# A change to a kernel

A Trainium2 kernel in raw Bass. Each change is traced through the code before it is run; then its result is given, and at the end why.

## The inputs

From the reference program:

~~~python
kernel_name = 'mk_gnn_preln_d1_gnn_r8_2806d4'
_drawn_inputs = setup_inputs
def setup_inputs(seed: int=0):
    np.random.seed(seed)
    _w = jnp.asarray
    def _rec_inputs():
        import jax
        import jax.numpy as jnp
        _gk = jax.random.key(seed)
        x = -0.000202 + 1 * jax.random.normal(jax.random.fold_in(_gk, 1), (12500, 64), jnp.float32)
        src = jax.random.randint(jax.random.fold_in(_gk, 2), (400000,), 0, 12500, jnp.int32)
        dst = jax.random.randint(jax.random.fold_in(_gk, 3), (400000,), 0, 12500, jnp.int32)
        _o = jnp.argsort(dst, stable=True)
        src = src[_o]
        dst = dst[_o]
        return (x, src, dst)
    x, src, dst = _rec_inputs()
    def _L0_gnn_setup():
        import jax, jax.numpy as jnp
        import numpy as np
        N_NODES = 12500
        N_EDGES = 200000
        IN_CH = 64
        OUT_CH = 64
        key = jax.random.key(seed)
        k1, k2, k3, k4 = jax.random.split(key, 4)
        x = jax.random.normal(k1, (N_NODES, IN_CH), dtype=jnp.float32)
        edge_index = jax.random.randint(k2, (2, N_EDGES), 0, N_NODES, dtype=jnp.int64)
        W1 = jax.random.normal(k3, (2 * IN_CH, OUT_CH), dtype=jnp.float32) * (1.0 / np.sqrt(2 * IN_CH))
        b1 = jnp.zeros((OUT_CH,), dtype=jnp.float32)
        W2 = jax.random.normal(k4, (OUT_CH, OUT_CH), dtype=jnp.float32) * (1.0 / np.sqrt(OUT_CH))
        b2 = jnp.zeros((OUT_CH,), dtype=jnp.float32)
        return {'x': x, 'edge_index': edge_index, 'W1': W1, 'b1': b1, 'W2': W2, 'b2': b2}
    _L0_gnn_all = _L0_gnn_setup()
    _L0_gnn_in = {k: v for k, v in _L0_gnn_all.items() if k in ('W1', 'b1', 'W2', 'b2')}
    del _L0_gnn_all
    return {'x': x, 'src': src, 'dst': dst, 'L0_gnn_W1': _L0_gnn_in['W1'], 'L0_gnn_b1': _L0_gnn_in['b1'], 'L0_gnn_W2': _L0_gnn_in['W2'], 'L0_gnn_b2': _L0_gnn_in['b2']}
def setup_inputs(seed=0):
    import zlib
    import numpy as np
    out = dict(_drawn_inputs(seed))
    spreads = {'L0_gnn_b1': (0.0, 0.1), 'L0_gnn_b2': (0.0, 0.1)}
    factors = {}
    for name, (base, spread) in spreads.items():
        noise = np.random.default_rng([zlib.crc32(name.encode()), seed]).standard_normal(out[name].shape)
        drawn = base * np.exp(spread * noise) if base else spread * noise
        out[name] = jnp.asarray(drawn.astype(out[name].dtype))
    for name, factor in factors.items():
        out[name] = (out[name] * factor).astype(out[name].dtype)
    return out
~~~

## The kernel

This version passes the check below. Parts that the changes do not touch are left out, as marked.

~~~python
from contextlib import ExitStack
import concourse.bass as bass
from concourse import mybir
F32 = mybir.dt.float32
BF16 = mybir.dt.bfloat16
FP16 = mybir.dt.float16
I32 = mybir.dt.int32
ALU = mybir.AluOpType
ACT = mybir.ActivationFunctionType
AX_X = mybir.AxisListType.X
FLT_MAX = 3.4028234663852886e38
EPS = 1e-5
P = 128
def edge_conv(nc, x, src, dst, W1, b1, W2, b2, out):
    N, C = x.shape
    E = src.shape[0]
    TILES = E // P
    CHUNK = 12
    RING = 26
    ITERS = TILES // (CHUNK * RING)
    CHUNKS = ITERS * RING
    TAIL = TILES - CHUNKS * CHUNK
    assert E == P * TILES and 0 < TAIL <= 8 and TAIL % 2 == 1
    W = CHUNK * C
    GROUP = 8
    GROUPS = (CHUNK + GROUP - 1) // GROUP
    NP = 125
    NJ = N // NP
    assert NP * NJ == N
    PIECES, PJ = 5, NJ // 5
    BLOCK = 320
    SAMPLES = E // BLOCK
    SCOLS = SAMPLES // NP
    assert SCOLS * NP == SAMPLES
    BLK_RING = 23
    BATCH = 10
    SEARCHES = NJ + 1
    AE_RING = 2
    KEEP = RING // 2
    SQUARES_AT, BLOCKS_AT = RING - 15, RING - 13
    assert RING % AE_RING == 0 and RING % 2 == 0 and BLK_RING * BLOCK <= 13 * W
    ZW, ZREP = 1250, 2
    ZEROS = TILES * C // (ZW * ZREP)
    OUT_OF_RANGE = float(1 << 22)
    OCTET = 8
    PAGES = -(-N // (OCTET * P))
    PARTS = 3
    QUARTER = 32
    assert N - (PAGES - 1) * OCTET * P <= OCTET * QUARTER and PARTS * QUARTER <= P
    KEYS_AHEAD, MATCH_AHEAD, PICK_AHEAD, CHOOSE_AHEAD = 4, 3, 2, 1
    FREE = 2
    GATHERED = CHUNK - 1
    PAGES_FIRST = PAGES // 2 + 1
    with ExitStack() as ctx:
        def sb(name, shape, dt=F32):
            return ctx.enter_context(nc.sbuf_tensor(name, shape, dt))
        def psum(name, shape, dt=F32):
            return ctx.enter_context(nc.psum_tensor(name, shape, dt))
        def sem(name):
            return ctx.enter_context(nc.semaphore(name))
        a_table = nc.dram_tensor("a_table", [N, C], F32).ap()
        b_table = nc.dram_tensor("b_table", [N, C], F32).ap()
        a_edges = nc.dram_tensor("a_edges", [E, C], F32).ap()
        states = nc.dram_tensor("states", [E, C], F32).ap()
        rows = sb("rows", [P, RING, W])
        a_fill = sb("a_fill", [P, AE_RING, W])
        state = sb("state", [P, 2, W])
        zt = sb("zt", [P, GROUPS, 512])
        src_idx = sb("src_idx", [P, RING, CHUNK], I32)
        same = sb("same", [P, TILES + CHUNK])
        keep = sb("keep", [P, KEEP, 2, CHUNK])
        dst_all = sb("dst_all", [P, TILES + 1], I32)
        shared = sb("shared", [P, PAGES * PARTS * OCTET * C // 2])
        xs = shared[:, 0:NJ * C].rearrange("p (j c) -> p j c", c=C)
        table = shared[:, :].bitcast(BF16).rearrange("p (g t w) -> p g t w", t=PARTS, w=OCTET * C)
        page = a_fill[:, :, :].rearrange("p s w -> p (s w)")[:, 0:2 * OCTET * C].rearrange(
            "p (s w) -> p s w", s=2)
        a_rows = sb("a_rows", [P, NJ, C])
        squares = rows[:, SQUARES_AT:SQUARES_AT + 2, :].rearrange("p s w -> p (s w)")[:, 0:PJ * C]
        ht = sb("ht", [P, 2, 256])
        blocks = rows[:, BLOCKS_AT:, :].rearrange("p s w -> p (s w)").bitcast(I32)[:, 0:BLK_RING * BLOCK].rearrange(
            "p (s k) -> p s k", k=BLOCK)
# ... lines 83 to 128 left out
        key_is = dst_all[:, 0:PAGES * P].bitcast(BF16).rearrange(
            "p (s g e) -> p s g e", s=2, e=P)
        behind = dst_all[:, PAGES * P:PAGES * P + P + OCTET * C + RING * OCTET]
        key_diag = behind[:, 0:P].bitcast(FP16).rearrange("p (s e) -> p s e", s=2)
        masked = behind[:, P:P + OCTET * C].bitcast(F32).rearrange(
# ... lines 134 to 167 left out
        ht_ps = sem("ht_ps")
        ht_ready = sem("ht_ready")
        ab_ps = sem("ab_ps")
        a_ready = sem("a_ready")
        b_ready = sem("b_ready")
        w1_ready = sem("w1_ready")
        b_stored = sem("b_stored")
        a_stored = sem("a_stored")
        scatter_ready = sem("scatter_ready")
        a_scattered = sem("a_scattered")
        lane_idx_ready = sem("lane_idx_ready")
        first_count = sem("first_count")
        fill_init = sem("fill_init")
        diag_ready = sem("diag_ready")
        caps_ps = sem("caps_ps")
        caps_ready = sem("caps_ready")
        same_ready = sem("same_ready")
        src_first = sem("src_first")
        chunk_open = sem("chunk_open")
        src_loaded = [sem(f"src_loaded{s}") for s in range(RING // 2)]
        gathered = [sem(f"gathered{s}") for s in range(RING)]
        a_loaded = [sem(f"a_loaded{s}") for s in range(AE_RING)]
        a_free = sem("a_free")
        keep_ready = sem("keep_ready")
        z_ready = sem("z_ready")
# ... lines 193 to 215 left out
        picked = sem("picked")
        chosen = sem("chosen")
        bits_split = sem("bits_split")
        bits_converted = sem("bits_converted")
# ... lines 220 to 222 left out
        out_nodes = out.rearrange("(p j) c -> p j c", p=NP)
        a_nodes = a_table.rearrange("(p j) c -> p j c", p=NP)
        b_nodes = b_table.rearrange("(p j) c -> p j c", p=NP)
        src_lanes = src.rearrange("(p t) -> p t", p=P)
        dst_lanes = dst.rearrange("(p t) -> p t", p=P)
        dst_blocks = dst.rearrange("(b k) -> b k", k=BLOCK)
        a_lanes = a_edges.rearrange("(p t) c -> p (t c)", p=P)
        state_lanes = states.rearrange("(p t) c -> p (t c)", p=P)
        def at(index, column):
            return bass.IndirectOffsetOnAxis(ap=index[:, column:column + 1], axis=0)
        def pairs(tiles):
            return [(k, min(2, tiles - k)) for k in range(0, tiles, 2)]
        def groups(tiles):
            return [(g, min(GROUP, tiles - g * GROUP)) for g in range((tiles + GROUP - 1) // GROUP)]
        block = ctx.enter_context(nc.Block())
        @block.sync
        def _(sp):
# ... lines 240 to 249 left out
            sp.dma_start(src_idx[:, :, :].rearrange("p r k -> p (r k)"),
                         src_lanes[:, 0:RING * CHUNK]).then_inc(src_first, 16)
            sp.dma_start(dst_all[:, 1:], dst_lanes).then_inc(dst_loaded, 16)
            zero_row = state[:, :, :].rearrange("p s w -> p (s w)")[:, 0:ZW].rearrange(
                "p (r w) -> p r w", r=1).to_broadcast((P, ZREP, ZW))
            sp.wait_ge(zero_row_set, 1)
            store_b = {9 + 2 * q: q for q in range(PIECES)}
            def clear(z, half, turn):
                if turn is not None:
                    sp.wait_ge(zeros_stored[half], turn)
                sp.dma_start(a_lanes[:, bass.ds(z * ZW * ZREP, ZW * ZREP)].rearrange("p (r w) -> p r w", w=ZW),
                             zero_row).then_inc(zeros_stored[half], 16)
            def load_page(g):
# ... lines 263 to 267 left out
                first_row = g * OCTET * P
                full = min(P, (N - first_row) // OCTET)
                part = b_table[first_row:first_row + full * OCTET, :].rearrange("(l e) c -> l (e c)", e=OCTET)
                rest = (N - first_row) % OCTET if full < P else 0
                for top in range(0, PARTS * QUARTER, QUARTER) if g == PAGES - 1 else (0,):
                    sp.dma_start(page[top:top + full, g % 2, :], part).then_inc(page_loaded[g % 2], 16)
                    if rest:
                        sp.dma_start(page[top + full:top + full + 1, g % 2, 0:rest * C],
                                     b_table[N - rest:N, :].rearrange("(o e) c -> o (e c)", o=1)
                                     ).then_inc(page_loaded[g % 2], 16)
            BUSY = 18
            for z in range(BUSY):
                clear(z, z % 2, 16 * (z // 2) if z >= 2 else None)
                if z in store_b:
                    q = store_b[z]
# ... lines 283 to 292 left out
            for k in range(RING // 2):
                sp.sem_inc(src_loaded[k], 32)
            for half in range(2):
                sp.wait_ge(zeros_stored[half], 16 * ZEROS // 2)
            sp.wait_ge(a_scattered, 16 * NJ)
            sp.wait_ge(page_part, PAGES * PARTS)
            sp.wait_ge(bits_split, KEYS_AHEAD)
            def load_a(c, k, tiles=CHUNK):
                sp.wait_ge(a_free, c + 1)
                sp.dma_start(a_fill[:, k % AE_RING, 0:tiles * C],
                             a_lanes[:, bass.ds(c * W, tiles * C)]).then_inc(a_loaded[k % AE_RING], 16)
            with sp.Fori(0, ITERS - 1) as i:
                for k in range(RING):
                    load_a(i * RING + k, k)
                    sp.wait_ge(gathered[k], (i + 1) * 16 * GATHERED)
                    sp.dma_start(src_idx[:, k, :], src_lanes[:, bass.ds((i * RING + RING + k) * CHUNK, CHUNK)]
                                 ).then_inc(src_loaded[k // 2], 16)
            for k in range(RING):
                load_a((ITERS - 1) * RING + k, k)
                if k == 0:
                    sp.wait_ge(gathered[0], ITERS * 16 * GATHERED)
                    sp.dma_start(src_idx[:, 0, 0:TAIL], src_lanes[:, CHUNKS * CHUNK:TILES]
                                 ).then_inc(src_loaded[0], 16)
                    sp.sem_inc(src_loaded[0], 16)
                    sp.sem_inc(src_loaded[1], 32)
            load_a(CHUNKS, RING, TAIL)
            sp.wait_ge(picked, CHUNKS + PICK_AHEAD + FREE)
            sp.wait_ge(head_stored, 16)
            sp.dma_start(xs[0:NP, :, :], x_nodes).then_inc(x_again, 16)
            for g in range(NJ // BATCH):
                sp.wait_ge(out_ready, g + 1)
                sp.dma_start(out_nodes[:, g * BATCH:(g + 1) * BATCH, :],
                             a_rows[0:NP, g * BATCH:(g + 1) * BATCH, :]).then_inc(out_stored, 16)
            sp.wait_ge(out_stored, 16 * (NJ // BATCH))
        @block.gpsimd
        def _(pool):
            nc.gpsimd.iota(rank_i[:, :], pattern=[[1, P + 1]], base=0, channel_multiplier=0).then_inc(pool_ranks, 1)
            nc.gpsimd.iota(page_i[:, :], pattern=[[P, PAGES]], base=0, channel_multiplier=1).then_inc(pool_ranks, 1)
            nc.gpsimd.iota(nid_i[0:NP, :], pattern=[[1, SEARCHES]], base=0, channel_multiplier=NJ).then_inc(pool_const, 1)
            nc.gpsimd.memset(ones[:, :], 1.0).then_inc(pool_step, 1)
            nc.gpsimd.memset(ident[:, :], 0.0).then_inc(pool_step, 1)
            nc.gpsimd.iota(lane_i[:, 0:1], pattern=[[0, 1]], base=-1, channel_multiplier=TILES).then_inc(pool_const, 1)
            pool.wait_ge(pool_step, 2)
            nc.gpsimd.affine_select(out=ident[:, :], in_=ident[:, :], compare_op=ALU.not_equal, fill=1.0, base=0,
                                    pattern=[[-1, P]], channel_multiplier=1).then_inc(pool_const, 1)
            def gather_chunk(slot, tiles=GATHERED):
                for t in range(tiles):
                    nc.gpsimd.indirect_dma_start(
                        out=rows[:, slot, t * C:(t + 1) * C], out_offset=None,
                        in_=b_table, in_offset=at(src_idx[:, slot, :], t)).then_inc(gathered[slot], 16)
            def search(a, b):
                for j in range(a, min(b, SEARCHES)):
                    if j >= BLK_RING:
                        pool.wait_ge(blk_used, j - BLK_RING + 1)
                    nc.gpsimd.indirect_dma_start(
                        out=blocks[0:NP, j % BLK_RING, :], out_offset=None,
                        in_=dst_blocks, in_offset=at(blk_idx[0:NP, :], j)).then_inc(blk_loaded[j % BLK_RING], 16)
            pool.wait_ge(blk_ready, 1)
            search(0, SEARCHES)
            pool.wait_ge(src_first, 16)
            pool.wait_ge(b_stored, 16 * PIECES)
            for c in range(RING - 1):
                if c == BLOCKS_AT:
                    pool.wait_ge(blk_used, SEARCHES)
                gather_chunk(c)
            pool.wait_ge(scatter_ready, 1)
            for half in range(2):
                pool.wait_ge(zeros_stored[half], 16 * ZEROS // 2)
            def scatter_a(a, b):
                for j in range(a, b):
                    nc.gpsimd.indirect_dma_start(
                        out=a_edges, out_offset=at(first_idx[0:NP, :], j), in_=a_rows[0:NP, j, :], in_offset=None,
                        bounds_check=E - 1, oob_is_err=False).then_inc(a_scattered, 16)
            scatter_a(0, BATCH)
            pool.wait_ge(lane_idx_ready, 1)
            pool.wait_ge(a_stored, 16)
            nc.gpsimd.indirect_dma_start(
                out=a_fill[:, AE_RING - 1, W - C:W], out_offset=None,
                in_=a_table, in_offset=at(dst_all[:, :], 1)).then_inc(fill_init, 16)
            scatter_a(BATCH, NJ)
            gather_chunk(RING - 1)
            with pool.Fori(1, ITERS) as i:
                for k in range(RING):
                    pool.wait_ge(z_turned, (i * RING + k - RING + 1) * GROUPS)
                    pool.wait_ge(src_loaded[k // 2], (i + 1) * 32)
                    pool.sem_inc(chunk_open, 1)
                    gather_chunk(k)
            pool.wait_ge(z_turned, (CHUNKS - RING + 1) * GROUPS)
            pool.wait_ge(src_loaded[0], (ITERS + 1) * 32)
            gather_chunk(0, TAIL)
            pool.wait_ge(state_stored[0], 16 * (CHUNKS // 2 + 2))
            pool.wait_ge(state_stored[1], 16 * (CHUNKS // 2 + 1))
            nc.gpsimd.indirect_dma_start(
                out=head[:, :], out_offset=None, in_=states, in_offset=at(lane_i, 1)).then_inc(head_loaded, 16)
            pool.wait_ge(head_ready, 1)
            nc.gpsimd.indirect_dma_start(
                out=states, out_offset=at(lane_i, 1), in_=head_new[:, :], in_offset=None).then_inc(head_stored, 16)
            pool.wait_ge(head_stored, 16)
            pool.wait_ge(maxima_preset, 1)
            for j in range(NJ):
                nc.gpsimd.indirect_dma_start(
                    out=a_rows[0:NP, j, :], out_offset=None, in_=states, in_offset=at(last_idx[0:NP, :], j),
                    bounds_check=E - 1, oob_is_err=False).then_inc(maxima[j // BATCH], 16)
        @block.scalar
        def _(act):
            act.dma_start(smp_i[0:NP, :], dst_blocks[:, 0:1].rearrange("(p m) o -> p (m o)", p=NP),
                          allow_slow_non_contiguous=True).then_inc(samples_loaded, 16)
            act.dma_start(dst_all[1:P, 0:1], dst_lanes[0:P - 1, TILES - 1:TILES],
                          allow_slow_non_contiguous=True).then_inc(dst_loaded, 16)
            for h in range(2):
# ... lines 403 to 405 left out
            def count_blocks(until):
                for j in range(counted[0], until):
                    act.wait_ge(blk_loaded[j % BLK_RING], 16 * (j // BLK_RING + 1))
                    if j >= 2:
                        act.wait_ge(blk_used, j - 1)
                    nc.scalar.activation(junk_act[0:NP, j % 2 * BLOCK:(j % 2 + 1) * BLOCK], blocks[0:NP, j % BLK_RING, :],
                                         ACT.Sign, scale=-1.0, bias=nid_half[0:NP, j:j + 1],
                                         accum_out=below[0:NP, j:j + 1]).then_inc(blk_used, 1)
                counted[0] = until
            def square(q):
                act.wait_ge(centred, q + 1)
                if q >= 1:
                    act.wait_ge(var_ready, q)
                nc.scalar.activation(squares[0:NP, :], xs[0:NP, q * PJ:(q + 1) * PJ, :].rearrange("p j c -> p (j c)"),
                                     ACT.Square).then_inc(squared, 1)
            def deviation(q):
                act.wait_ge(var_ready, q + 1)
                nc.scalar.activation(stat[0:NP, q, 3, :], stat[0:NP, q, 2, :], ACT.Sqrt, scale=1.0 / C,
                                     bias=eps[0:NP, :]).then_inc(sd_ready, 1)
            def evacuate(g):
                if g < NJ // 4:
                    act.wait_ge(ht_ps, g + 1)
                    if g >= 2:
                        act.wait_ge(ab_ps, g - 1)
                    nc.scalar.activation(ht[:, g % 2, 0:2 * NP], ps_t[:, g % 2, 0:2 * NP], ACT.Relu).then_inc(ht_ready, 1)
                if g >= 1:
                    act.wait_ge(a_ready, g)
                    nc.scalar.activation(xs[0:NP, 4 * (g - 1):4 * g, :],
                                         ps_m[0:NP, (g - 1) % 2, :].rearrange("p (j w) -> p j w", j=4)[:, :, C:2 * C],
                                         ACT.Copy).then_inc(b_ready, 1)
# ... lines 436 to 447 left out
            act.wait_ge(lane_idx_ready, 1)
            nc.scalar.activation(junk_act[:, 0:TILES], dst_all[:, 1:], ACT.Sign, scale=-1.0, bias=lane[:, 0:1],
                                 accum_out=lane[:, 1:2]).then_inc(first_count, 1)
            def flags(c, k, tiles=CHUNK):
                now = same[:, bass.ds(c * CHUNK, CHUNK)]
                nc.scalar.activation(keep[:, k % KEEP, 0, :], now, ACT.Relu)
                nc.scalar.activation(keep[:, k % KEEP, 1, :], now, ACT.Copy, scale=FLT_MAX).then_inc(keep_ready, 1)
            def spread_keys(c, k):
                act.wait_ge(bits_split, c + 1)
                act.wait_ge(octets_marked, c - 1 + FREE)
                nc.scalar.activation(key_octet[:, k % 2, :], key_bits[:, k % 2, :], ACT.Copy).then_inc(bits_converted, 1)
                act.wait_ge(bits_converted, c + 1)
                act.wait_ge(keys_turned, c - 1 + FREE)
                nc.scalar.activation(key_diag[:, k % 2, :], ident_h[:, :], ACT.Copy,
                                     scale=key_octet[:, k % 2, 0:1]).then_inc(keys_spread, 1)
            def mask(c, k):
                act.wait_ge(picked, c + 1 + FREE)
                act.wait_ge(octets_marked, c + 1 + FREE)
                act.wait_ge(chosen, c + FREE)
                for o in range(OCTET):
                    last = nc.scalar.activation(masked[:, o, :], ps_g[:, k % 2, o * C:(o + 1) * C], ACT.Copy,
                                                scale=octet_is[:, k % RING, o:o + 1])
                last.then_inc(octet_masked, 1)
            def step(c, k, tiles=CHUNK):
                if tiles == CHUNK:
                    flags(c + 1, k + 1)
                    spread_keys(c + KEYS_AHEAD, k + KEYS_AHEAD)
                for g, n in groups(tiles):
                    act.wait_ge(z_turned, c * GROUPS + g + 1)
                    full = n // 2 * P
                    last = nc.scalar.activation(zt[:, g, 0:full], ps_t[:, g, 0:full], ACT.Relu)
                    if n % 2:
                        last = nc.scalar.activation(zt[0:C, g, full:full + P], ps_t[0:C, g, full:full + P], ACT.Relu)
                    last.then_inc(relu_done, 1)
                if tiles == CHUNK:
                    mask(c + CHOOSE_AHEAD, k + CHOOSE_AHEAD)
                act.wait_ge(max_step, c * CHUNK + tiles + 1)
                act.dma_start(state_lanes[:, bass.ds(c * W, tiles * C)], state[:, k % 2, 0:tiles * C]
                              ).then_inc(state_stored[k % 2], 16)
            for g in range(PAGES):
# ... lines 488 to 491 left out
                if g == 0:
                    act.wait_ge(b_stored, 16 * PIECES)
                for t in range(PARTS):
                    if t >= 1:
                        act.wait_ge(page_left, 1 + g * (PARTS - 1) + t)
                    nc.scalar.activation(table[:, g, t, :], page[:, g % 2, :], ACT.Copy).then_inc(page_part, 1)
            act.wait_ge(page_part, PAGES * PARTS)
            for t in range(1, PARTS):
                quarter = slice(t * QUARTER, (t + 1) * QUARTER)
                nc.scalar.activation(table[quarter, PAGES - 1, 0, :], table[quarter, PAGES - 1, t, :],
                                     ACT.Copy).then_inc(table_ready, 1)
            act.wait_ge(same_ready, 1)
            flags(0, 0)
            for half in range(2):
                act.sem_inc(state_stored[half], 16)
            act.sem_inc(octet_masked, FREE)
            act.sem_inc(keys_spread, FREE)
            for c in range(-KEYS_AHEAD, 0):
                spread_keys(c + KEYS_AHEAD, c + KEYS_AHEAD)
            mask(0, 0)
            act.wait_ge(a_scattered, 16 * NJ)
            nc.scalar.activation(a_rows[0:NP, :, :], b2_rows[0:NP, :].rearrange("p (o c) -> p o c", o=1)
                                 .to_broadcast((NP, NJ, C)), ACT.Copy, scale=-1.0).then_inc(maxima_preset, 1)
            with act.Fori(0, ITERS) as i:
                for k in range(RING):
                    step(i * RING + k, k)
            step(CHUNKS, 0, TAIL)
            act.wait_ge(state_stored[0], 16 * (CHUNKS // 2 + 2))
            act.wait_ge(state_stored[1], 16 * (CHUNKS // 2 + 1))
        @block.tensor
        def _(pe):
            pe.wait_ge(samples_marked, 1)
# ... lines 524 to 529 left out
            def turn_h(g):
                if 4 * g % PJ == 0:
                    pe.wait_ge(h_ready, 4 * g // PJ + 1)
                if g >= 2:
                    pe.wait_ge(ht_ready, g - 1)
                for a in range(2):
                    last = nc.tensor.transpose(ps_t[:, g % 2, a * NP:(a + 1) * NP],
                                               xs[0:NP, 4 * g + 2 * a:4 * g + 2 * a + 2, :].rearrange("p j c -> p (j c)"),
                                               ident[0:NP, 0:NP])
                last.then_inc(ht_ps, 1)
            def products(g):
                pe.wait_ge(ht_ready, g + 1)
                if g >= 2:
                    pe.wait_ge(a_ready, g - 1)
                    pe.wait_ge(b_ready, g - 1)
                for a in range(2):
                    last = nc.tensor.matmul(ps_m[0:NP, g % 2, a * 2 * P:(a + 1) * 2 * P], ht[:, g % 2, a * NP:(a + 1) * NP],
                                            w1_diag[:, :, :, :].rearrange("p h w n -> p (h w n)"), start=True, stop=True)
                last.then_inc(ab_ps, 1)
# ... lines 549 to 563 left out
            def turn_keys(c, k):
                pe.wait_ge(keys_spread, c + 1 + FREE)
                pe.wait_ge(keys_matched, c - 1 + FREE)
                nc.tensor.matmul(ps_k[k % 2], ones_h[:, :], key_diag[:, k % 2, :], start=True, stop=True).then_inc(keys_turned, 1)
            def pick(c, k, pages):
                half = k % 2
                if pages[0] == 0:
                    pe.wait_ge(keys_matched, c + 1 + FREE)
                    pe.wait_ge(octet_masked, c - 1 + FREE)
                for g in pages:
                    for t in range(PARTS if g < PAGES - 1 else 1):
                        last = nc.tensor.matmul(ps_g[:, half, :], key_is[:, half, g, :], table[:, g, t, :],
                                                start=(g, t) == (0, 0), stop=g == PAGES - 1)
                if pages[-1] == PAGES - 1:
                    last.then_inc(picked, 1)
            def step(c, k, tiles=CHUNK):
                whole = tiles == CHUNK
                for g, n in groups(tiles):
                    pe.wait_ge(z_ready, c * GROUPS + g + 1)
                    for a, m in pairs(n):
                        t = g * GROUP + a
                        last = nc.tensor.transpose(ps_t[0:m * C, g, a * C:a * C + P],
                                                   rows[:, k, t * C:(t + m) * C], ident[:, :])
                    last.then_inc(z_turned, 1)
                if whole:
                    pick(c + PICK_AHEAD, k + PICK_AHEAD, range(PAGES_FIRST))
                for g, n in groups(tiles):
                    pe.wait_ge(relu_done, c * GROUPS + g + 1)
                    for a, m in pairs(n):
                        last = nc.tensor.matmul(ps_m[:, g, a * C:(a + m) * C], zt[0:m * C, g, a * C:a * C + P],
                                                w2_pair[0:m * C, 0:m * C], start=True, stop=True)
                    last.then_inc(messages, 1)
                if whole:
                    turn_keys(c + KEYS_AHEAD, k + KEYS_AHEAD)
                    pick(c + PICK_AHEAD, k + PICK_AHEAD, range(PAGES_FIRST, PAGES))
# ... lines 599 to 609 left out
            step(CHUNKS, 0, TAIL)
            pe.wait_ge(max_step, CHUNKS * CHUNK + TAIL + 1)
            nc.tensor.transpose(ps_s[0:C, P:2 * P], state[:, 0, (TAIL - 1) * C:TAIL * C], ident[:, :]).then_inc(last_turned, 1)
            pe.wait_ge(carry_ready, 1)
            nc.tensor.transpose(ps_s[:, 2 * P:2 * P + C], carry_cap[:, :], ident[0:C, 0:C]).then_inc(carry_turned, 1)
        @block.vector
        def _(dve):
            steps = [0]
            def link(instruction):
                steps[0] += 1
                instruction.then_inc(dve_step, 1)
                dve.wait_ge(dve_step, steps[0])
# ... lines 622 to 647 left out
            dve.wait_ge(pool_const, 3)
            nc.vector.tensor_scalar(nid_half[0:NP, :], nid_i[0:NP, :], -0.5, None, ALU.add).then_inc(consts_set, 1)
            dve.wait_ge(samples_counted, 1)
            link(nc.vector.tensor_scalar(blk[0:NP, :], ps_s[0:NP, 0:SEARCHES], -1.0, 0.0, ALU.add, ALU.max))
# ... lines 652 to 658 left out
            def piece(q):
                return xs[0:NP, q * PJ:(q + 1) * PJ, :]
            def spread(values):
                return values.rearrange("p (j o) -> p j o", o=1).to_broadcast((NP, PJ, C))
            def centre(q):
                dve.wait_ge(x_loaded[q], 16)
                s = stat[0:NP, q, :, :]
                link(nc.vector.tensor_reduce(s[:, 0, :], piece(q), AX_X, ALU.add))
                link(nc.vector.tensor_scalar(s[:, 1, :], s[:, 0, :], 1.0 / C, None, ALU.mult))
                nc.vector.tensor_tensor(piece(q), piece(q), spread(s[:, 1, :]), ALU.subtract).then_inc(centred, 1)
            def scale(q):
                s = stat[0:NP, q, :, :]
                dve.wait_ge(squared, q + 1)
                nc.vector.tensor_reduce(s[:, 2, :], squares[0:NP, :].rearrange("p (j c) -> p j c", c=C),
                                        AX_X, ALU.add).then_inc(var_ready, 1)
                dve.wait_ge(sd_ready, q + 1)
                link(nc.vector.reciprocal(s[:, 4, :], s[:, 3, :]))
                nc.vector.tensor_tensor(piece(q), piece(q), spread(s[:, 4, :]), ALU.mult).then_inc(h_ready, 1)
# ... lines 677 to 681 left out
            def lanes():
                dve.wait_ge(dst_loaded, 32)
                nc.vector.tensor_scalar(lane[:, 0:1], dst_all[:, 1:2], 0.5, None, ALU.add).then_inc(lane_idx_ready, 1)
                link(nc.vector.tensor_tensor(same[:, 0:TILES], dst_all[:, 1:], dst_all[:, 0:TILES], ALU.is_equal))
                link(nc.vector.tensor_tensor(lane[:, 2:3], dst_all[:, 1:2], dst_all[:, TILES:TILES + 1], ALU.is_equal))
                link(nc.vector.tensor_tensor(lane[:, 3:4], lane[:, 2:3], same[:, 0:1], ALU.mult))
                dve.wait_ge(pool_const, 3)
                nc.vector.tensor_scalar(diag[:, 0, :], ident[:, :], same[:, 0:1], None, ALU.mult)
                nc.vector.tensor_scalar(diag[:, 1, :], ident[:, :], lane[:, 3:4], None, ALU.mult).then_inc(diag_ready, 1)
                dve.wait_ge(diag_ready, 1)
                nc.vector.tensor_scalar(same[:, 0:TILES], same[:, 0:TILES], 2.0, -1.0, ALU.mult, ALU.add).then_inc(same_ready, 1)
                dve.wait_ge(caps_ps, 1)
                link(nc.vector.tensor_scalar(caps[:, :, :].rearrange("p f q -> p (f q)"), ps_s[0:C, 0:2 * P],
                                             2.0, -1.0, ALU.mult, ALU.add))
                link(nc.vector.tensor_scalar(caps[:, :, :], caps[:, :, :], FLT_MAX, None, ALU.mult))
            for g in range(NJ // 4):
                dve.wait_ge(ab_ps, g + 1)
                nc.vector.tensor_tensor(a_rows[0:NP, 4 * g:4 * g + 4, :],
                                        ps_m[0:NP, g % 2, :].rearrange("p (j w) -> p j w", j=4)[:, :, 0:C],
                                        b1_rows[0:NP, :].rearrange("p (o c) -> p o c", o=1).to_broadcast((NP, 4, C)),
                                        ALU.add).then_inc(a_ready, 1)
            lanes()
            dve.wait_ge(blk_used, SEARCHES)
            link(nc.vector.tensor_scalar(below[0:NP, :], below[0:NP, :], 0.5, BLOCK / 2.0, ALU.mult, ALU.add))
            link(nc.vector.scalar_tensor_tensor(first[0:NP, :], blk[0:NP, :], float(BLOCK), below[0:NP, :], ALU.mult, ALU.add))
            link(nc.vector.tensor_tensor(empty[0:NP, :], first[0:NP, 0:NJ], first[0:NP, 1:SEARCHES], ALU.is_equal))
            nc.vector.scalar_tensor_tensor(first_idx[0:NP, :], empty[0:NP, :], OUT_OF_RANGE, first[0:NP, 0:NJ],
                                           ALU.mult, ALU.add).then_inc(scatter_ready, 1)
            link(nc.vector.tensor_scalar(tmp_n[0:NP, :], first[0:NP, 1:SEARCHES], -1.0, 0.0, ALU.add, ALU.max))
            nc.vector.scalar_tensor_tensor(last_idx[0:NP, :], empty[0:NP, :], OUT_OF_RANGE, tmp_n[0:NP, :],
                                           ALU.mult, ALU.add)
            dve.wait_ge(first_count, 1)
            link(nc.vector.tensor_scalar(lane[:, 4:5], lane[:, 1:2], float(TILES), 0.5, ALU.add, ALU.mult))
            link(nc.vector.tensor_copy(lane[:, 5:6], lane_i[:, 0:1]))
            nc.vector.tensor_tensor(lane_i[:, 1:2], lane[:, 4:5], lane[:, 5:6], ALU.add).then_inc(caps_ready, 1)
            nc.vector.tensor_copy(ident_h[:, :], ident[:, :])
            link(nc.vector.tensor_copy(page_keys[:, :], page_i[:, :]))
            for t in range(1, PARTS):
                quarter = page_keys[t * QUARTER:(t + 1) * QUARTER, PAGES - 1:PAGES]
                nc.vector.tensor_scalar(quarter, quarter, -float(t * QUARTER), None, ALU.add)
            nc.vector.tensor_copy(octets[:, :], rank[:, 0:OCTET]).then_inc(picks_set, 1)
            for g in range(PAGES):
                for t in range(PARTS - 1):
                    dve.wait_ge(page_part, g * PARTS + t + 1)
                    nc.vector.tensor_tensor(page[:, g % 2, :], page[:, g % 2, :], table[:, g, t, :],
                                            ALU.subtract).then_inc(page_left, 1)
            for half in range(2):
                dve.wait_ge(zeros_stored[half], 16 * ZEROS // 2)
            nc.vector.memset(state[:, 1, W - C:W], -FLT_MAX).then_inc(a_free, AE_RING - 1)
            dve.wait_ge(fill_init, 16)
            dve.wait_ge(a_free, AE_RING - 1)
            dve.wait_ge(picks_set, 1)
            dve.sem_inc(max_step, 1)
            dve.sem_inc(octets_marked, FREE)
            dve.sem_inc(keys_matched, FREE)
            dve.sem_inc(chosen, FREE)
            dve.wait_ge(src_first, 16)
            def fill_ready(c, k, i):
                slot = k % AE_RING
                dve.wait_ge(a_loaded[slot], (i * (RING // AE_RING) + k // AE_RING + 1) * 16)
                dve.wait_ge(keep_ready, c + 1)
            def fill(c, k, t):
                slot = k % AE_RING
                if t == 0:
                    before = a_fill[:, (slot - 1) % AE_RING, W - C:W]
                else:
                    before = a_fill[:, slot, (t - 1) * C:t * C]
                    dve.wait_ge(fill_step, c * CHUNK + t)
                if t == 1:
                    dve.sem_inc(a_free, 1)
                here = a_fill[:, slot, t * C:(t + 1) * C]
                nc.vector.scalar_tensor_tensor(here, before, keep[:, k % KEEP, 0, t:t + 1], here,
                                               ALU.mult, ALU.add).then_inc(fill_step, 1)
            def add(c, k, i, tiles=CHUNK):
                dve.wait_ge(fill_step, (c + 1) * CHUNK)
                if tiles == CHUNK:
                    dve.wait_ge(gathered[k], (i + 1) * 16 * GATHERED)
                    dve.wait_ge(chosen, c + 1 + FREE)
                else:
                    dve.wait_ge(gathered[k], (ITERS * GATHERED + tiles) * 16)
                for g, n in groups(tiles):
                    part = slice(g * GROUP * C, (g * GROUP + n) * C)
                    nc.vector.tensor_tensor(rows[:, k, part], rows[:, k, part], a_fill[:, k % AE_RING, part],
                                            ALU.add).then_inc(z_ready, 1)
            def maximum(c, k, t):
                half = k % 2
                g, r = divmod(t, GROUP)
                if r == 0:
                    dve.wait_ge(messages, c * GROUPS + g + 1)
                if t == 0:
                    before = state[:, 1 - half, W - C:W]
                else:
                    before = state[:, half, (t - 1) * C:t * C]
                dve.wait_ge(max_step, c * CHUNK + t + 1)
                nc.vector.scalar_tensor_tensor(state[:, half, t * C:(t + 1) * C], before,
                                               keep[:, k % KEEP, 1, t:t + 1], ps_m[:, g, r * C:(r + 1) * C],
                                               ALU.min, ALU.max).then_inc(max_step, 1)
            def split_src(c, k, i):
                column = src_idx[:, k, CHUNK - 1:CHUNK]
                dve.wait_ge(src_loaded[k // 2], (i + 1) * 32)
                dve.wait_ge(keys_spread, c - 1 + FREE)
                nc.vector.tensor_scalar(key_bits[:, k % 2, 0:1], column, 3, None, ALU.logical_shift_right)
                nc.vector.tensor_scalar(key_bits[:, k % 2, 1:2], column, OCTET - 1, None,
                                        ALU.bitwise_and).then_inc(bits_split, 1)
            def mark_octets(c, k):
                dve.wait_ge(bits_converted, c + 1)
                nc.vector.tensor_scalar(octet_is[:, k, :], octets[:, :], key_octet[:, k % 2, 1:2], None,
                                        ALU.is_equal).then_inc(octets_marked, 1)
            def match_keys(c, k):
                half = k % 2
                dve.wait_ge(keys_turned, c + 1 + FREE)
                dve.wait_ge(picked, c - 1 + FREE)
                nc.vector.tensor_tensor(
                    key_is[:, half, :, :],
                    ps_k[half].rearrange("p (o e) -> p o e", o=1).to_broadcast((P, PAGES, P)),
                    page_keys[:, :].rearrange("p (g o) -> p g o", o=1).to_broadcast((P, PAGES, P)),
                    ALU.is_equal).then_inc(keys_matched, 1)
            def choose(c, k):
                dve.wait_ge(octet_masked, c + 1 + FREE)
                nc.vector.tensor_reduce(rows[:, k, W - C:W], masked[:, :, :].rearrange("p o c -> p c o"),
                                        AX_X, ALU.add).then_inc(chosen, 1)
            def prepare_picks(c, k, i, match=True):
                def ahead(chunks):
                    return c + chunks, (k + chunks) % RING
                split_src(*ahead(KEYS_AHEAD), i + (k + KEYS_AHEAD) // RING)
                if match:
                    match_keys(*ahead(MATCH_AHEAD))
                mark_octets(*ahead(KEYS_AHEAD))
            for c in range(-KEYS_AHEAD, 0):
                prepare_picks(c, c, 0, match=c >= -MATCH_AHEAD)
            choose(0, 0)
            LEAD = 2
            fill_ready(0, 0, 0)
            for t in range(CHUNK):
                fill(0, 0, t)
            with dve.Fori(0, ITERS) as i:
                for k in range(RING):
                    c = i * RING + k
                    add(c, k, i)
                    prepare_picks(c, k, i)
                    fill_ready(c + 1, (k + 1) % RING, i + (k + 1) // RING)
                    dve.wait_ge(state_stored[k % 2], (i * (RING // 2) + k // 2 + 1) * 16)
                    for t in range(CHUNK + LEAD):
                        if t == CHUNK - 2:
                            choose(c + CHOOSE_AHEAD, (k + CHOOSE_AHEAD) % RING)
                        if t < CHUNK:
                            fill(c + 1, (k + 1) % RING, t)
                        if t >= LEAD:
                            maximum(c, k, t - LEAD)
            add(CHUNKS, 0, ITERS, TAIL)
            dve.wait_ge(state_stored[0], (ITERS * (RING // 2) + 1) * 16)
            for t in range(TAIL):
                maximum(CHUNKS, 0, t)
            dve.wait_ge(last_turned, 1)
            nc.vector.memset(carry[:, 0:1], -FLT_MAX)
            link(nc.vector.tensor_tensor_scan(carry[:, 1:P], caps[:, 1, 0:P - 1], ps_s[0:C, P:2 * P - 1], -FLT_MAX,
                                              ALU.min, ALU.max))
            nc.vector.tensor_tensor(carry_cap[:, :], carry[:, :], caps[:, 0, :], ALU.min).then_inc(carry_ready, 1)
            dve.wait_ge(carry_turned, 1)
            dve.wait_ge(head_loaded, 16)
            nc.vector.tensor_tensor(head_new[:, :], head[:, :], ps_s[:, 2 * P:2 * P + C], ALU.max).then_inc(head_ready, 1)
            dve.wait_ge(x_again, 16)
            for g in range(NJ // BATCH):
                dve.wait_ge(maxima[g], 16 * BATCH)
                part = a_rows[0:NP, g * BATCH:(g + 1) * BATCH, :]
                link(nc.vector.tensor_tensor(part, part, b2_rows[0:NP, :].rearrange("p (o c) -> p o c", o=1)
                                             .to_broadcast((NP, BATCH, C)), ALU.add))
                nc.vector.tensor_tensor(part, part, xs[0:NP, g * BATCH:(g + 1) * BATCH, :], ALU.add).then_inc(out_ready, 1)
_INS = ["x", "src", "dst", "L0_gnn_W1", "L0_gnn_b1", "L0_gnn_W2", "L0_gnn_b2"]
def kernel(**inputs):
# ... lines 852 to 857 left out
    for name in _INS:
        a = _np.ascontiguousarray(inputs[name])
        arrays[f"in_{name}_dram"] = a
        args.append(nc.dram_tensor(f"in_{name}_dram", a.shape, _mybir.dt.from_np(a.dtype), kind="ExternalInput").ap())
    shape = arrays["in_x_dram"].shape
    args.append(nc.dram_tensor("out_dram", shape, _mybir.dt.float32, kind="ExternalOutput").ap())
# ... lines 864 to 867 left out
~~~

## The check

Each version is built for the chip and then run in the instruction-level simulator with its race detector on. The run must end, and the outputs must be finite and agree with the reference within bounds. A version can fail by a data race, a semaphore race, a deadlock, NaN or inf, wrong values, a read of memory that it has not written, or a refusal by the build. The simulator fills memory that was never written with NaN and refuses most reads of bytes that still belong to an earlier tile.

## Change 1, to the kernel above

~~~diff
--- before.py
+++ after.py
@@ -47,9 +47,10 @@
     PARTS = 3
     QUARTER = 32
     assert N - (PAGES - 1) * OCTET * P <= OCTET * QUARTER and PARTS * QUARTER <= P
-    KEYS_AHEAD, MATCH_AHEAD, PICK_AHEAD, CHOOSE_AHEAD = 4, 3, 2, 1
+    KEYS_AHEAD, MATCH_AHEAD, PICK_AHEAD, CHOOSE_AHEAD = 5, 4, 3, 2
     FREE = 2
     GATHERED = CHUNK - 1
+    FILL_AHEAD = 3
     PAGES_FIRST = PAGES // 2 + 1
     with ExitStack() as ctx:
         def sb(name, shape, dt=F32):
@@ -67,7 +68,7 @@
         state = sb("state", [P, 2, W])
         zt = sb("zt", [P, GROUPS, 512])
         src_idx = sb("src_idx", [P, RING, CHUNK], I32)
-        same = sb("same", [P, TILES + CHUNK])
+        same = sb("same", [P, TILES + (FILL_AHEAD + 1) * CHUNK])
         keep = sb("keep", [P, KEEP, 2, CHUNK])
         dst_all = sb("dst_all", [P, TILES + 1], I32)
         shared = sb("shared", [P, PAGES * PARTS * OCTET * C // 2])
@@ -177,7 +178,7 @@
         a_scattered = sem("a_scattered")
         lane_idx_ready = sem("lane_idx_ready")
         first_count = sem("first_count")
-        fill_init = sem("fill_init")
+        ends_gathered = sem("ends_gathered")
         diag_ready = sem("diag_ready")
         caps_ps = sem("caps_ps")
         caps_ready = sem("caps_ready")
@@ -314,8 +315,10 @@
                     sp.dma_start(src_idx[:, 0, 0:TAIL], src_lanes[:, CHUNKS * CHUNK:TILES]
                                  ).then_inc(src_loaded[0], 16)
                     sp.sem_inc(src_loaded[0], 16)
-                    sp.sem_inc(src_loaded[1], 32)
+                    for ahead in range(1, -(-KEYS_AHEAD // 2)):
+                        sp.sem_inc(src_loaded[ahead], 32)
             load_a(CHUNKS, RING, TAIL)
+            sp.sem_inc(a_loaded[(CHUNKS + 1) % AE_RING], 16)
             sp.wait_ge(picked, CHUNKS + PICK_AHEAD + FREE)
             sp.wait_ge(head_stored, 16)
             sp.dma_start(xs[0:NP, :, :], x_nodes).then_inc(x_again, 16)
@@ -335,11 +338,11 @@
             pool.wait_ge(pool_step, 2)
             nc.gpsimd.affine_select(out=ident[:, :], in_=ident[:, :], compare_op=ALU.not_equal, fill=1.0, base=0,
                                     pattern=[[-1, P]], channel_multiplier=1).then_inc(pool_const, 1)
-            def gather_chunk(slot, tiles=GATHERED):
+            def gather_chunk(slot, tiles=GATHERED, done=None):
                 for t in range(tiles):
                     nc.gpsimd.indirect_dma_start(
                         out=rows[:, slot, t * C:(t + 1) * C], out_offset=None,
-                        in_=b_table, in_offset=at(src_idx[:, slot, :], t)).then_inc(gathered[slot], 16)
+                        in_=b_table, in_offset=at(src_idx[:, slot, :], t)).then_inc(done or gathered[slot], 16)
             def search(a, b):
                 for j in range(a, min(b, SEARCHES)):
                     if j >= BLK_RING:
@@ -368,7 +371,7 @@
             pool.wait_ge(a_stored, 16)
             nc.gpsimd.indirect_dma_start(
                 out=a_fill[:, AE_RING - 1, W - C:W], out_offset=None,
-                in_=a_table, in_offset=at(dst_all[:, :], 1)).then_inc(fill_init, 16)
+                in_=a_table, in_offset=at(dst_all[:, :], 1)).then_inc(ends_gathered, 16)
             scatter_a(BATCH, NJ)
             gather_chunk(RING - 1)
             with pool.Fori(1, ITERS) as i:
@@ -379,7 +382,7 @@
                     gather_chunk(k)
             pool.wait_ge(z_turned, (CHUNKS - RING + 1) * GROUPS)
             pool.wait_ge(src_loaded[0], (ITERS + 1) * 32)
-            gather_chunk(0, TAIL)
+            gather_chunk(0, TAIL, ends_gathered)
             pool.wait_ge(state_stored[0], 16 * (CHUNKS // 2 + 2))
             pool.wait_ge(state_stored[1], 16 * (CHUNKS // 2 + 1))
             nc.gpsimd.indirect_dma_start(
@@ -470,7 +473,7 @@
                 last.then_inc(octet_masked, 1)
             def step(c, k, tiles=CHUNK):
                 if tiles == CHUNK:
-                    flags(c + 1, k + 1)
+                    flags(c + FILL_AHEAD, k + FILL_AHEAD)
                     spread_keys(c + KEYS_AHEAD, k + KEYS_AHEAD)
                 for g, n in groups(tiles):
                     act.wait_ge(z_turned, c * GROUPS + g + 1)
@@ -501,14 +504,16 @@
                 nc.scalar.activation(table[quarter, PAGES - 1, 0, :], table[quarter, PAGES - 1, t, :],
                                      ACT.Copy).then_inc(table_ready, 1)
             act.wait_ge(same_ready, 1)
-            flags(0, 0)
+            for c in range(FILL_AHEAD):
+                flags(c, c)
             for half in range(2):
                 act.sem_inc(state_stored[half], 16)
             act.sem_inc(octet_masked, FREE)
             act.sem_inc(keys_spread, FREE)
             for c in range(-KEYS_AHEAD, 0):
                 spread_keys(c + KEYS_AHEAD, c + KEYS_AHEAD)
-            mask(0, 0)
+            for c in range(CHOOSE_AHEAD):
+                mask(c, c)
             act.wait_ge(a_scattered, 16 * NJ)
             nc.scalar.activation(a_rows[0:NP, :, :], b2_rows[0:NP, :].rearrange("p (o c) -> p o c", o=1)
                                  .to_broadcast((NP, NJ, C)), ACT.Copy, scale=-1.0).then_inc(maxima_preset, 1)
@@ -728,7 +733,7 @@
             for half in range(2):
                 dve.wait_ge(zeros_stored[half], 16 * ZEROS // 2)
             nc.vector.memset(state[:, 1, W - C:W], -FLT_MAX).then_inc(a_free, AE_RING - 1)
-            dve.wait_ge(fill_init, 16)
+            dve.wait_ge(ends_gathered, 16)
             dve.wait_ge(a_free, AE_RING - 1)
             dve.wait_ge(picks_set, 1)
             dve.sem_inc(max_step, 1)
@@ -752,14 +757,13 @@
                 here = a_fill[:, slot, t * C:(t + 1) * C]
                 nc.vector.scalar_tensor_tensor(here, before, keep[:, k % KEEP, 0, t:t + 1], here,
                                                ALU.mult, ALU.add).then_inc(fill_step, 1)
-            def add(c, k, i, tiles=CHUNK):
+            def add(c, k, i, full):
                 dve.wait_ge(fill_step, (c + 1) * CHUNK)
-                if tiles == CHUNK:
-                    dve.wait_ge(gathered[k], (i + 1) * 16 * GATHERED)
-                    dve.wait_ge(chosen, c + 1 + FREE)
-                else:
-                    dve.wait_ge(gathered[k], (ITERS * GATHERED + tiles) * 16)
-                for g, n in groups(tiles):
+                dve.wait_ge(gathered[k], (full + 1) * 16 * GATHERED)
+                if k == 0:
+                    dve.wait_ge(ends_gathered, 16 + i // ITERS * (16 * TAIL))
+                dve.wait_ge(chosen, c + 1 + FREE)
+                for g, n in groups(CHUNK):
                     part = slice(g * GROUP * C, (g * GROUP + n) * C)
                     nc.vector.tensor_tensor(rows[:, k, part], rows[:, k, part], a_fill[:, k % AE_RING, part],
                                             ALU.add).then_inc(z_ready, 1)
@@ -809,26 +813,33 @@
                 mark_octets(*ahead(KEYS_AHEAD))
             for c in range(-KEYS_AHEAD, 0):
                 prepare_picks(c, c, 0, match=c >= -MATCH_AHEAD)
+            LEAD = 2
+            def fill_all(c):
+                fill_ready(c, c, 0)
+                for t in range(CHUNK):
+                    fill(c, c, t)
             choose(0, 0)
-            LEAD = 2
-            fill_ready(0, 0, 0)
-            for t in range(CHUNK):
-                fill(0, 0, t)
+            fill_all(0)
+            add(0, 0, 0, 0)
+            choose(1, 1)
+            fill_all(1)
             with dve.Fori(0, ITERS) as i:
                 for k in range(RING):
                     c = i * RING + k
-                    add(c, k, i)
+                    if k + 1 < RING:
+                        add(c + 1, k + 1, i, i)
+                    else:
+                        add(c + 1, 0, i + 1, (i + 1) % ITERS)
                     prepare_picks(c, k, i)
-                    fill_ready(c + 1, (k + 1) % RING, i + (k + 1) // RING)
+                    fill_ready(c + 2, (k + 2) % RING, i + (k + 2) // RING)
                     dve.wait_ge(state_stored[k % 2], (i * (RING // 2) + k // 2 + 1) * 16)
                     for t in range(CHUNK + LEAD):
                         if t == CHUNK - 2:
                             choose(c + CHOOSE_AHEAD, (k + CHOOSE_AHEAD) % RING)
                         if t < CHUNK:
-                            fill(c + 1, (k + 1) % RING, t)
+                            fill(c + 2, (k + 2) % RING, t)
                         if t >= LEAD:
                             maximum(c, k, t - LEAD)
-            add(CHUNKS, 0, ITERS, TAIL)
             dve.wait_ge(state_stored[0], (ITERS * (RING // 2) + 1) * 16)
             for t in range(TAIL):
                 maximum(CHUNKS, 0, t)
~~~

### Trace

1. Hunks, in order.
- Constants: the AHEAD values go from 4,3,2,1 to 5,4,3,2, and `FILL_AHEAD = 3` is new.
- `same` grows to TILES+48 columns.
- `fill_init` becomes `ends_gathered`.
- SP end: `src_loaded[1]` and now `src_loaded[2]` get +32, and `a_loaded[1]` gets +16.
- Pool: the tail gather signals `ends_gathered`.
- ScalarE: `flags` runs three chunks ahead, with prologues for flags and mask.
- VectorE: `add` takes `full`, always adds 12 tiles and runs one chunk earlier. Fill runs two ahead and choose two ahead. The final tail `add` goes.

Numbers: TILES 3125, ITERS 10, CHUNKS 260, TAIL 5, PAGES 13, KEEP 13.

2. `same` and `keep`. The last `flags` is chunk 262, columns 3144..3155, inside 3173. The writer of columns from 3125 on is in left-out lines and is not judged. Growth is 144 bytes. `flags(c+3)` reuses the slot of chunk c-10. ScalarE step c-1 has already waited for `max_step` of chunk c-1, so that slot's readers are finished. The count is 3+260 = 263, and the last `fill_ready(261)` asks for 262.

3. `a_fill`, two slots. `fill(c,1)` raises `a_free` to c+2, so `load_a(c+1)` may overwrite the slot of chunk c-1. Was `add(c-1)` earlier? In trip c-2 the code issues `add(c-1)` and then `fill(c,...)`. VectorE is a strict FIFO, and the wait on `fill_step` before `sem_inc(a_free,1)` follows a fill issued after that add. In the prologue `add(0)` precedes `fill_all(1)`. `add(c+1)` waits for `fill_step` of chunk c+1, which also covers the operand of `fill(c+2,0)`.

4. Phantom chunk 261. `fill_ready(261,1,10)` wants `a_loaded[1]` at 131*16. Odd chunks 1..259 give 130, and the SP increment gives the last. Can that increment stand in for chunk 259's load? It follows `load_a(260)`, which waits for `a_free` 261, raised by `fill(259,1)` after the wait for 130*16. It cannot.

5. PSUM. `add(c+1)` now precedes `maximum(c)`, so `z_ready` no longer shows that `ps_m` has been read. PE could reach chunk c+1's matmuls early, but they wait for `relu_done` of c+1. ScalarE writes that relu only after `act.wait_ge(max_step, c * CHUNK + tiles + 1)` of step c. That line closes `ps_m` and also `zt`. Transposes of c+1 follow PE's own `relu_done` waits for c, which close `ps_t`.

6. Tail. `add(260,0,10,0)` waits for `gathered[0]` at 176, already met, then `ends_gathered` at 16+80 = 96: the one end gather and all five tail gathers. Pool issues these after `z_turned` for chunk 234. The other columns of the slot hold finite old sums. Column 11 comes from `choose(260)` in trip 258. The build's lowering of `i // ITERS` and `% ITERS` on the loop value is not settled by printed lines.

7. Look-ahead chain. Trip c splits c+5, matches c+4, chooses c+2. `match(c+4)` needs turn c+4 from PE step c-1 and pick c+2 from the same step. `mark(c+5)` needs `spread_keys(c+5)` at the head of ScalarE step c. `choose(c+2)` needs mask c+2 in ScalarE step c, before its `max_step` wait. No cycle appears. In the prologue `mask(1)` needs `chosen` 3 from `choose(0)`, and that needs only `mask(0)`. PE's prologue is left out. Two-deep buffers keep their c-1+FREE waits. SP's final `picked` is 265, equal to 263 picks plus 2.

8. `src_loaded` at the end. `split_src` runs to chunk 264, so semaphores 0, 1 and 2 need 352. `range(1, 3)` supplies 1 and 2, so totals fit. Is each early increment ordered after the previous wait? SP executes them in the last round at k = 0, after `load_a(234)` and `gathered[0]` at 1760. `load_a(234)` needs `a_free` 235, raised by `fill(233,1)` in trip 231. Before that fill, `prepare_picks(231)` ran `split_src(236)`, which waits for `src_loaded[1]` at 320. So index 1 is closed: both DMAs of slots 2 and 3 are in.

9. The same for index 2. Slots 4 and 5 of the last round are chunks 238 and 239. `split_src(238)` runs in trip 233, two trips after the `a_free` that SP saw. `gathered[0]` at 1760 shows that Pool passed `src_loaded[0]` at 320 for chunk 234; Pool waits on index 2 only at chunk 238. SP itself never waits for its src DMAs. So before the increment only 288 is proved by waits on that semaphore, and if nothing else orders the two 16s they may be outstanding: 288 + 32 would then meet the wait for 320 without either DMA.

10. Could queue order repair it? Those DMAs were issued around chunks 212 and 213, on SP's queue before later `load_a` transfers. The Trainium skill's DMA page says completion is not FIFO per issuing engine, so it is doubtful whether later `a_loaded` counts cover them. If they do not, Pool's gather of chunk 238 and VectorE's split read `src_idx` slot 4 on a wait with two possible sources. The old look-ahead closed exactly this: `split_src(236)` ran in trip 232, ahead of `fill(233,1)` in that trip, and index 2 was never incremented there.

11. Weighing. In time the two loads should land long before the increment, so values and progress should hold. The ordering proof is nevertheless in doubt at `sp.sem_inc(src_loaded[ahead], 32)` for `ahead` = 2. An order-based detector would be expected to report a wait that different increments can meet. The new `ps_m` ordering is sound through `max_step`. The forecast is a semaphore race, with a pass possible if the detector judges only increments that were outstanding in its own schedule.

Verdict before the run: it fails with a semaphore race (chance of passing: 42 in 100).

### Result

The version passed the check. It also gave the right result on a Trainium2 chip.

## Why change 1 passed

A near version failed with a semaphore race:

~~~text
SemaphoreRace: DVE (I-10595) waits for semaphore $209 gathered25 >= 80, which can be met by Pool (I-2234) (incremented it to 16), Pool (I-2237) (incremented it to 32), Pool (I-2240) (incremented it to 48), Pool (I-2243) (incremented it to 64), Pool (I-2246) (incremented it to 80) and also by Pool (I-2252) (incremented it to 112), Pool (I-2255) (incremented it to 128), Pool (I-2258) (incremented it to 144), Pool (I-2261) (incremented it to 160), Pool (I-2264) (incremented it to 176): on hardware the wait may pass after either.
~~~

From that version to this one (the hunks that bear on the fault; one other is left out):

~~~diff
--- before.py
+++ after.py
@@ -339,9 +339,9 @@
             nc.gpsimd.affine_select(out=ident[:, :], in_=ident[:, :], compare_op=ALU.not_equal, fill=1.0, base=0,
                                     pattern=[[-1, P]], channel_multiplier=1).then_inc(pool_const, 1)
-            def gather_chunk(slot, tiles=GATHERED):
+            def gather_chunk(slot, tiles=GATHERED, done=None):
                 for t in range(tiles):
                     nc.gpsimd.indirect_dma_start(
                         out=rows[:, slot, t * C:(t + 1) * C], out_offset=None,
-                        in_=b_table, in_offset=at(src_idx[:, slot, :], t)).then_inc(gathered[slot], 16)
+                        in_=b_table, in_offset=at(src_idx[:, slot, :], t)).then_inc(done or gathered[slot], 16)
             def search(a, b):
                 for j in range(a, min(b, SEARCHES)):
@@ -372,5 +372,5 @@
             nc.gpsimd.indirect_dma_start(
                 out=a_fill[:, AE_RING - 1, W - C:W], out_offset=None,
-                in_=a_table, in_offset=at(dst_all[:, :], 1)).then_inc(fill_init, 16)
+                in_=a_table, in_offset=at(dst_all[:, :], 1)).then_inc(ends_gathered, 16)
             scatter_a(BATCH, NJ)
             gather_chunk(RING - 1)
@@ -383,5 +383,5 @@
             pool.wait_ge(z_turned, (CHUNKS - RING + 1) * GROUPS)
             pool.wait_ge(src_loaded[0], (ITERS + 1) * 32)
-            gather_chunk(0, TAIL)
+            gather_chunk(0, TAIL, ends_gathered)
             pool.wait_ge(state_stored[0], 16 * (CHUNKS // 2 + 2))
             pool.wait_ge(state_stored[1], 16 * (CHUNKS // 2 + 1))
@@ -734,5 +734,5 @@
                 dve.wait_ge(zeros_stored[half], 16 * ZEROS // 2)
             nc.vector.memset(state[:, 1, W - C:W], -FLT_MAX).then_inc(a_free, AE_RING - 1)
-            dve.wait_ge(fill_init, 16)
+            dve.wait_ge(ends_gathered, 16)
             dve.wait_ge(a_free, AE_RING - 1)
             dve.wait_ge(picks_set, 1)
@@ -760,6 +760,7 @@
             def add(c, k, i, full):
                 dve.wait_ge(fill_step, (c + 1) * CHUNK)
-                dve.wait_ge(gathered[k], (i * GATHERED + TAIL) * 16)
                 dve.wait_ge(gathered[k], (full + 1) * 16 * GATHERED)
+                if k == 0:
+                    dve.wait_ge(ends_gathered, 16 + i // ITERS * (16 * TAIL))
                 dve.wait_ge(chosen, c + 1 + FREE)
                 for g, n in groups(CHUNK):
~~~

The place most easily broken is the tail wait, because `add` now serves the tail inside the loop. The near version put `dve.wait_ge(gathered[k], (i * GATHERED + TAIL) * 16)` ahead of the full wait for every slot. With i = 0 that is 5 × 16 = 80, while eleven gathers raise the same semaphore to 176. The message names five Pool increments up to 80 and five others up to 176: the count did not identify which gathers had finished. This rule comes from the message; the Trainium skill's DMA page likewise warns that DMAs sharing a semaphore can fill an intermediate count.

The passing version waits on `gathered[k]` only for whole chunks, multiples of 176. Tail gathers signal `ends_gathered`, and `16 + i // ITERS * (16 * TAIL)` asks 16 before the tail and 96 for it, the total of the end gather and five tail gathers. Tail increments cannot meet the waits at 16: `pool.wait_ge(z_turned, (CHUNKS - RING + 1) * GROUPS)` is 470, after chunk 234 is turned, and `add(234)`, the last such wait, precedes that. The earlier `maximum` reads of `ps_m` are kept safe by ScalarE's `max_step` wait.

The trace in hindsight. The run reported no such race. "Pool waits on index 2 only at chunk 238" was treated as late, but Pool runs ahead: its wait for 320 opens at `z_turned` (238 − 26 + 1) × 2 = 426, when chunk 212 is turned. SP's increment needs `fill(233,1)`, in trip 231. Nineteen trips separate them, so both loads would likely have been seen long before. Step 9 also passed over `pool.sem_inc(chunk_open, 1)`, which follows that wait: no printed line waits for it, so an edge may run through the left-out lines. The printed lines still give no edge from that wait to SP's increment, but the path through `a_loaded` and `a_free` orders the increment after both loads; the chip pass alone does not prove the order.

Step 6 had the right totals, 176 and 96, but did not ask whether tail increments could meet the earlier waits at 16. The `z_turned` wait it mentioned answers that. Steps 3, 4 and 5 recount correctly.

To carry over. When a tail shares a loop body with full chunks, check that every semaphore wait asks for the total of all DMAs that may then be in flight on it, apart from those whose increments are ordered after the increments it counts, or give the tail its own semaphore.
